# A change to a kernel

A Trainium2 kernel in raw Bass. Each change is traced through the code before it is run; then its result is given, and at the end why.

## The inputs

From the reference program:

~~~python
kernel_name = 'mk_macaron_d2_jaxref_r8_13ceb9'
~~~

The reference program's inputs, by name, type and shape:

~~~text
L0_attn_x: float32 [8, 256, 128]
L0_attn_w_qkv: float32 [384, 128]
L0_attn_b_qkv: float32 [384]
L0_attn_w_lepe: float32 [128, 1, 3]
L0_attn_b_lepe: float32 [128]
L0_ffn_router_w: float32 [64, 128]
L0_ffn_w_gate: float32 [64, 128, 96]
L0_ffn_w_up: float32 [64, 128, 96]
L0_ffn_w_down: float32 [64, 96, 128]
L0_ffn_ws_gate_up: float32 [128, 192]
L0_ffn_ws_down: float32 [96, 128]
L1_attn_Wq: float32 [128, 1024]
L1_attn_bq: float32 [1024]
L1_attn_Wk: float32 [128, 1024]
L1_attn_Wv: float32 [128, 1024]
L1_attn_Wproj: float32 [1024, 128]
L1_attn_bproj: float32 [128]
L1_attn_Wr: float32 [128, 160]
L1_attn_br: float32 [160]
L1_attn_b_nd: float32 [10, 128]
L1_ffn_Wg: float32 [128, 8]
L1_ffn_bg: float32 [8]
L1_ffn_W1: float32 [8, 128, 512]
L1_ffn_b1: float32 [8, 512]
L1_ffn_W2: float32 [8, 512, 128]
L1_ffn_b2: float32 [8, 128]
~~~

## The kernel

This version passes the check below. Parts that the changes do not touch are left out, as marked.

~~~python
from contextlib import ExitStack
import numpy as np
import concourse.bass as bass
from concourse import mybir
F32 = mybir.dt.float32
BF16 = mybir.dt.bfloat16
F16 = mybir.dt.float16
I32 = mybir.dt.int32
F32R = mybir.dt.float32r
ALU = mybir.AluOpType
ACT = mybir.ActivationFunctionType
AX = mybir.AxisListType
ds = bass.ds
P = 128
BATCH = 8
SEQ = 256
TOKENS = BATCH * SEQ
TILES = TOKENS // P
# ... lines 19 to 21 left out
E1, F1 = 8, 512
FC1 = F1 // P
H1, D1, NB1, SPAN = 16, 64, 10, 128
CH = H1 // 2
RH = 8
# ... lines 27 to 31 left out
    def on(self, ins):
        self.n += 1
        ins.then_inc(self.sem, 1)
        return self.n
class Core:
# ... lines 37 to 44 stand in the diff
        s = self.sem_ctx.enter_context(self.nc.semaphore(name))
        self.stage_sems.append(s)
        return s
    def indirect(self, totals):
        own = [(self.indirect_sems[i], self.indirect_counts[i]) for i in range(len(totals))]
        for i, n in enumerate(totals):
            self.indirect_counts[i] += n
        return own
    def wait_input(self, eng, q):
        eng.wait_ge(self.input_loaded[q], 16)
class Front:
    K, ROW, REGION = 2, 132, TOKENS
    group = 4
    groups = TILES // group
    SPANS = (slice(0, group), slice(group, TILES))
    ABSENT, TAKEN = -3.0e38, 3.0e38
    NOWHERE = 1 << 20
    PASSES = 2 * TOKENS // P + E1 - 1
    TILES_OUT = E1 * TOKENS // P + E1 - 1
    def __init__(self, core, name, ctx, w, fills):
        nc = core.nc
        sb = lambda n, s, d=F32: ctx.enter_context(nc.sbuf_tensor(f"{name}_{n}", s, d))
        sem = lambda n: core.sem(f"{name}_{n}")
        K, group = self.K, self.group
        self.core, self.w, self.fills = core, w, fills
        self.slots_dram = fills.slots_dram
        self.rows = sb("rows", [P, self.groups, K, group, self.ROW])
        self.xnT = sb("xnT", [P, group * P])
# ... lines 73 to 83 left out
        self.top = sb("top", [P, group, 8])
        self.repl = sb("repl", [P, group, 2 * E1])
        self.most = sb("most", [P, TILES])
        self.sel = sb("sel", [P, TILES, E1], BF16)
        self.run = sb("run", [P, self.groups + 1, E1], BF16)
# ... lines 89 to 91 left out
        self.both = sb("both", [P, TILES])
        self.where = sb("where", [P, K, TILES])
        self.slot = sb("slot", [P, K, TILES], I32)
# ... lines 95 to 105 left out
        self.numbered = sem("numbered")
        self.sel_ready = sem("sel_ready")
        self.run_ready = sem("run_ready")
        self.ranked = sem("ranked")
        self.slots_ready = sem("slots_ready")
# ... lines 111 to 117 stand in the diff
    def tiles(self, g):
        return slice(self.group * g, self.group * g + self.group)
    def fill(self, pool):
        pool.memset(self.logit[:, :, E1:2 * E1], self.ABSENT).then_inc(self.absent_filled, 1)
        pool.iota(self.offset[:, :], [[self.REGION, E1]], base=0, channel_multiplier=0,
                  allow_small_or_imprecise_dtypes=True).then_inc(self.offset_filled, 1)
    def number(self, pool, g):
        K, G = self.K, self.group
        rows = self.rows[:, g, :, :, :]
        pool.iota(rows[:, :, :, P:P + 1].rearrange("p k t n -> p k (t n)").bitcast(I32), [[1, K], [K, G]],
                  base=K * G * g, channel_multiplier=K * TILES).then_inc(self.numbered, 1)
        pool.memset(rows[:, :, :, P + 1:self.ROW], 0.0).then_inc(self.numbered, 1)
    def scatter(self, pool, g):
        for k in range(self.K):
            for t in range(self.group):
                at = self.slot[:, k, self.group * g + t:self.group * g + t + 1]
# ... lines 134 to 140 stand in the diff
            last = pe.transpose(out[:, P * t:P * t + P], self.rows[:, g, 0, t, 0:P], self.core.ident[:, :])
        return last
    def logits(self, pe, g, out):
        pe.wait_ge(self.loaded, 32)
        pe.wait_ge(self.xnT_ready, g + 1)
        for t in range(self.group):
# ... lines 147 to 149 left out
    def rank(self, pe, g, out):
        G, core = self.group, self.core
        flat = self.sel[:, self.tiles(g), :].rearrange("p t e -> p (t e)")
        each = lambda ap: ap.unsqueeze(1).to_broadcast([ap.shape[0], G, E1])
        pe.wait_ge(self.sel_ready, g + 1)
        pe.matmul(out[:, 0:G * E1], core.tri[:, :], flat, start=True, stop=False, skip_group_check=True)
        for d in range(1, G):
            pe.matmul(out[:, E1 * d:G * E1], core.ones[:, :], flat[:, 0:E1 * (G - d)], start=False, stop=False,
                      skip_group_check=True)
        if g:
            pe.wait_ge(self.run_ready, g)
            pe.matmul(out[:, 0:G * E1], core.ones[:, :], each(self.run[:, g, :]), start=False, stop=False,
                      skip_group_check=True)
        pe.wait_ge(self.offset_filled, 1)
        return pe.matmul(out[:, 0:G * E1], core.ones[0:1, :], each(self.offset[:, :]), start=False, stop=True,
                         skip_group_check=True)
    def route(self, dve, step, g, ps):
        K, G, tiles = self.K, self.group, self.tiles(g)
# ... lines 168 to 170 left out
        step(dve.tensor_tensor(self.logit[:, tiles, 0:E1], ps[:, 0:G * E1].rearrange("p (t e) -> p t e", e=E1),
                               self.bg[:, :].unsqueeze(1).to_broadcast([P, G, E1]), ALU.add))
# ... lines 173 to 176 left out
        step(dve.memset(self.top[:, :, K:8], self.ABSENT))
# ... lines 178 to 180 left out
        step(dve.tensor_scalar(self.sel[:, tiles, :], self.repl[:, :, 0:E1], 1.0e38, None, ALU.is_gt))
        dve.sem_inc(self.sel_ready, 1)
    def count(self, dve, step, g):
        if g:
            step(dve.tensor_reduce(self.new[:, :], self.sel[:, self.tiles(g), :].rearrange("p t e -> p e t"), AX.X,
                                   ALU.add))
            step(dve.tensor_tensor(self.run[:, g + 1, :], self.run[:, g, :], self.new[:, :], ALU.add))
        else:
            step(dve.tensor_reduce(self.new[:, :], self.sel[:, self.tiles(g), :].rearrange("p t e -> p e t"), AX.X,
                                   ALU.add))
            step(dve.tensor_copy(self.run[:, 1, :], self.new[:, :]))
        dve.sem_inc(self.run_ready, 1)
# ... lines 193 to 200 left out
    def deviation(self, act, h):
        if not h:
            act.activation(self.unused[:, 0:1], self.core.ones[:, 0:1], ACT.Sqrt)
        half = self.SPANS[h]
        act.wait_ge(self.var_ready, h + 1)
        act.activation(self.std[:, half], self.ve[:, half], ACT.Sqrt).then_inc(self.std_ready, 1)
    def statistics(self, dve, step, h):
        half = self.SPANS[h]
# ... lines 209 to 214 left out
        dve.tensor_scalar(self.ve[:, half], self.mean_var[:, half, 1], EPS, None, ALU.add).then_inc(self.var_ready, 1)
    def root(self, dve, step, h):
        half = self.SPANS[h]
# ... lines 218 to 236 left out
    def double(self, act, g):
        act.wait_ge(self.xn_ready, self.group * (g + 1))
        act.activation(self.rows[:, g, 1, :, 0:P], self.rows[:, g, 0, :, 0:P], ACT.Copy).then_inc(self.rows_doubled, 1)
class Early:
    GH = RH // 2
# ... lines 242 to 245 left out
        self.core = core
# ... lines 247 to 255 left out
        sb = lambda n, s, d=F32: ctx.enter_context(self.core.nc.sbuf_tensor(f"early_{n}", s, d))
# ... lines 257 to 266 left out
        sb = lambda n, s: ctx.enter_context(self.core.nc.sbuf_tensor(f"early_raw_{n}", s, F32))
# ... lines 268 to 277 left out
    def write_pads(self, sp):
        sp.wait_ge(self.pad_filled, 1)
        for s in range(2):
            for q in range(2):
                rows = self.z[s][q].ap().rearrange("(p h n) -> p h n", h=H1, n=ZW)
                for side in ((2 * SPAN,), (0, 2 * SPAN))[q]:
                    sp.dma_start(rows[:, :, side:side + SPAN],
                                 self.pad[:, :].unsqueeze(1).to_broadcast([P, H1, SPAN])).then_inc(self.pads_written, 16)
# ... lines 286 to 295 left out
    def sync(self, sp):
# ... lines 297 to 301 left out
        sp.dma_start(self.bp_row[:, :], w["bproj"].unsqueeze(0).to_broadcast([P, P])).then_inc(self.loaded, 16)
# ... lines 303 to 314 left out
    def rest(self, eng, i):
        raw, parts = self.cuts[i]
        if not i:
            eng.wait_ge(self.loaded, self.LOADS * 16)
            eng.tensor_scalar(self.bq[:, 1, :], self.bq[:, 0, :], -float(D1) ** -0.5, None, ALU.mult).then_inc(self.prepared, 1)
        eng.wait_ge(self.w_high, i + 1)
        rest_part(eng, parts[1], raw, parts[0]).then_inc(self.w_rest, 1)
class Ahead:
    def __init__(self, core):
        self.core = core
# ... lines 325 to 329 left out
        sb = lambda n, s, d=F32: ctx.enter_context(self.core.nc.sbuf_tensor(f"ahead_{n}", s, d))
# ... lines 331 to 347 left out
    def sync(self, sp):
        w = self.w
        sp.dma_start(self.bqkv[:, :, :], w["b_qkv"].unsqueeze(0).to_broadcast([P, 3, P])).then_inc(self.loaded, 16)
        sp.dma_start(self.wqkv[:, :, :], w["w_qkv"]).then_inc(self.loaded, 16)
        sp.dma_start(self.taps[:, :, :], w["w_lepe"].unsqueeze(0).to_broadcast([P, P, 3])).then_inc(self.loaded, 16)
        sp.dma_start(self.lepe_bias[:, :, :], w["b_lepe"].unsqueeze(0).to_broadcast([P, P, 1])).then_inc(self.loaded, 16)
        sp.dma_start(self.cos[:, :, :], w["rope_cos"]).then_inc(self.loaded, 16)
        sp.dma_start(self.sin[:, :, :], w["rope_sin"]).then_inc(self.loaded, 16)
    def step(self, pool, ins):
        pool.wait_ge(self.steps.sem, self.steps.on(ins))
    def constants(self, pool):
# ... lines 359 to 364 left out
        groups = self.head[:, :].rearrange("p (g j) -> p g j", j=HG)
# ... lines 366 to 392 left out
class Fills:
# ... lines 394 to 405 left out
    def sync(self, sp):
        sp.wait_ge(self.empty_filled, 2)
        source = self.empty[:, :, :].rearrange("p a n -> p (a n)").unsqueeze(1)
        for slots in self.slots:
            sp.dma_start(slots[1:1 + P * self.PER, :].rearrange("(p r a) n -> p r (a n)", p=P, a=self.ROWS),
                         source.to_broadcast([P, self.PER // self.ROWS, self.ROWS * Front.ROW])).then_inc(self.emptied, 16)
# ... lines 412 to 417 left out
def wait_sent(eng, sent, n):
    sem, before = sent
    eng.wait_ge(sem, before + n)
def bcast(ap, n):
    return ap.unsqueeze(len(ap.shape)).to_broadcast(list(ap.shape) + [n])
def constants(core):
    nc, ctx = core.nc, core.ctx
    core.x = ctx.enter_context(nc.sbuf_tensor("x", [P, TILES, P], F32))
    core.ident = ctx.enter_context(nc.sbuf_tensor("ident", [P, P], F32))
    core.identb = ctx.enter_context(nc.sbuf_tensor("identb", [P, P], BF16))
    core.tri = ctx.enter_context(nc.sbuf_tensor("tri", [P, P], BF16))
    core.before = ctx.enter_context(nc.sbuf_tensor("before", [P, P], BF16))
    core.ones = ctx.enter_context(nc.sbuf_tensor("ones", [P, P], BF16))
    core.psum = ctx.enter_context(nc.psum_tensor("psum", [P, 8, 512], F32))
    core.bank = [core.psum[:, i, :] for i in range(8)]
    core.const_filled = core.sem("const_filled")
    core.const_ready = core.sem("const_ready")
    def pool(eng):
# ... lines 436 to 439 left out
        eng.memset(core.ones[:, :], 1.0).then_inc(core.const_ready, 1)
# ... lines 441 to 449 left out
    def __init__(self, core, ctx, name, xn=None, padded=False):
        nc = core.nc
        self.core, self.padded = core, padded
        sb = lambda n, s, d=F32: ctx.enter_context(nc.sbuf_tensor(f"{name}_{n}", s, d))
# ... lines 454 to 475 left out
        def step(ins):
            dve.wait_ge(c.sem, c.on(ins))
# ... lines 478 to 523 left out
class QuarterNorm(LayerNorm):
    def __init__(self, core, ctx, name, banks, padded=False):
        super().__init__(core, ctx, name, padded=padded)
        nc = core.nc
        sb = lambda n: ctx.enter_context(nc.sbuf_tensor(f"{name}_{n}", [P, TILES], F32))
# ... lines 529 to 532 left out
    def step(self, dve, ins):
        dve.wait_ge(self.steps.sem, self.steps.on(ins))
# ... lines 535 to 538 left out
    def moments_of(self, dve, first, end):
        own = slice(first, end)
# ... lines 541 to 543 left out
        dve.tensor_scalar(self.ve[:, own], self.mean_var[:, own, 1], EPS, None, ALU.add).then_inc(self.var_ready, 1)
    def roots(self, dve, first, end, n):
        own = slice(first, end)
# ... lines 547 to 552 left out
    def guess(self, dve, first, end, n):
        own = slice(first, end)
        half, rstd = self.newton[:, own].bitcast(I32), self.rstd[:, own].bitcast(I32)
        dve.wait_ge(self.var_ready, n)
        self.step(dve, dve.tensor_scalar(half, self.ve[:, own].bitcast(I32), 1, None, ALU.logical_shift_right))
        self.step(dve, dve.tensor_scalar(rstd, half, -1.0, float(0x5F3759DF), ALU.mult, ALU.add))
    def refine(self, pool, step, first, end):
        own = slice(first, end)
        rstd, t, ve = self.rstd[:, own], self.newton[:, own], self.ve[:, own]
# ... lines 562 to 566 left out
    def shifts(self, dve, first, end):
        own = slice(first, end)
        dve.scalar_tensor_tensor(self.shift[:, own], self.mean_var[:, own, 0], -1.0, self.rstd[:, own], ALU.mult,
# ... lines 570 to 583 left out
    return pe.matmul(out, lhs[0], rhs[0], start=False, stop=stop)
def mixture_one(core, name, ctx, w):
    nc = core.nc
    sb = lambda n, s, d=F32: ctx.enter_context(nc.sbuf_tensor(f"{name}_{n}", s, d))
    bank = core.bank
# ... lines 589 to 599 stand in the diff
    FULL = TOKENS // SLOTS
    fill = sb("fill", [P, FULL])
    full = sb("full", [P, E1, FULL])
    cmp = sb("cmp", [P, E1, E1])
    tiles_of = sb("tiles_of", [P, E1])
    gap = sb("gap", [P, E1])
# ... lines 606 to 611 stand in the diff
    tile_sum = sb("tile_sum", [P, PASSES])
    tile_skip = sb("tile_skip", [P, PASSES])
    tile_at = sb("tile_at", [1, PASSES], I32)
    tile_expert = sb("tile_expert", [1, PASSES], I32)
    ex = sb("ex", [P, TILES, E1])
# ... lines 617 to 619 left out
    weight = sb("weight", [P, K, TILES])
    OUT, B2, B1 = F1, 2 * F1, 2 * F1 + P
    ALL = B1 + FC1
    w_all = sb("w_all", [P, E1, ALL])
    wt = [sb(f"wt{i}", [P, ALL]) for i in range(WBUF)]
    xin = sb("xin", [P, PASSES, ROW])
    xT = sb("xT", [P, 2, SLOTS])
    hT = sb("hT", [P, 2, FC1, SLOTS])
# ... lines 628 to 634 stand in the diff
    chain = sem("chain")
    counted = sem("counted")
    at_ready = sem("at_ready")
# ... lines 638 to 646 stand in the diff
    weight_ready = sem("weight_ready")
    x_loaded = [sem(f"x_loaded{i}") for i in range(len(GROUPS))]
    x_turned = sem("x_turned")
    xT_ready = sem("xT_ready")
    h_done = sem("h_done")
# ... lines 652 to 656 left out
    early = core.early if name == "f1" else None
    def sync(sp):
# ... lines 659 to 663 left out
        sp.dma_start(w_all[:, :, B2:B1], w["b2"].unsqueeze(0).to_broadcast([P, E1, P])).then_inc(w_loaded, 16)
        sp.dma_start(w_all[:, :, B1:ALL], w["b1"]).then_inc(w_loaded, 16)
        if early:
            early.sync(sp)
        regions = fr.slots_dram[1:1 + Front.TILES_OUT * SLOTS, :].rearrange("(a p) n -> p a n", p=P)
        def number(i):
            return sp.value_load(tile_at[0:1, i:i + 1], min_val=0, max_val=Front.TILES_OUT - 1)
        def read(first, end, numbers):
            for g, (a, b) in enumerate(GROUPS):
# ... lines 673 to 686 stand in the diff
        for q in range(4):
            sp.dma_start(back[:, 4 * q:4 * q + 4, :, :], rows_back[:, 4 * q:4 * q + 4, :, :]).then_inc(back_loaded[q], 16)
        if name == "g1":
            for q in range(4):
                sp.wait_ge(x_final, q + 1)
                sp.dma_start(core.out_rows[:, 4 * q:4 * q + 4, :], core.x[:, 4 * q:4 * q + 4, :]).then_inc(core.stored, 16)
    def gpsimd(pool):
        if early:
            early.gpsimd(pool)
        fr.fill(pool)
        for g in range(fr.groups):
            fr.number(pool, g)
        pool.memset(lower[:, :, :], 1.0).then_inc(lower_filled, 1)
        pool.iota(fill[:, :], [[SLOTS, FULL]], base=0, channel_multiplier=0,
                  allow_small_or_imprecise_dtypes=True).then_inc(lower_ready, 1)
        pool.iota(tile_number[:, :], [[1, PASSES]], base=0, channel_multiplier=0,
                  allow_small_or_imprecise_dtypes=True).then_inc(lower_ready, 1)
        pool.memset(taken[:, E1:E1 + 1], 0.0).then_inc(lower_ready, 1)
        pool.wait_ge(lower_filled, 1)
        pool.affine_select(out=lower[:, :, :], in_=lower[:, :, :], compare_op=ALU.is_gt, fill=0.0,
                           base=0, pattern=[[1, E1], [-1, E1]], channel_multiplier=0).then_inc(lower_ready, 1)
        fr.fills.wait(pool)
        pool.wait_ge(fr.numbered, 2 * fr.groups)
        for g in range(fr.groups):
# ... lines 711 to 713 left out
        for i in range(PASSES):
            pool.wait_ge(y_ready, i + 1)
            pool.indirect_dma_start(back_dram[:, :],
                                    bass.IndirectOffsetOnAxis(ap=xin[:, i, P:P + 1].bitcast(I32), axis=0),
                                    y[i % YBUF][:, :], None, bounds_check=K * TOKENS - 1,
                                    oob_is_err=False).then_inc(y_sent[i % YBUF][0], 16)
    def tensor(pe):
        def turned(g):
            fr.turn(pe, g, bank[g]).then_inc(fr.turned, 1)
        def logits(g):
# ... lines 724 to 732 stand in the diff
        turned(1)
        logits(1)
        rank(1)
        count(0)
        turned(2)
        logits(2)
# ... lines 739 to 746 stand in the diff
                pe.matmul(bank[3], core.ones[:, :], some, start=True, stop=True)
        warm()
        def turn(i):
            g = next(g for g, (_, end) in enumerate(GROUPS) if i < end)
            pe.wait_ge(x_loaded[g], 16 * (GROUPS[g][1] - GROUPS[g][0]))
            if i >= 2:
                pe.wait_ge(xT_ready, i - 1)
            else:
                pe.wait_ge(fr.slots_ready, 3 + i)
            pe.transpose(bank[6 + i % 2][:, 0:P], xin[:, i, 0:P], core.ident[:, :]).then_inc(x_turned, 1)
        def hidden(i):
# ... lines 758 to 761 left out
            for c in range(FC1):
                last = pe.matmul(bank[i % 2][:, P * c:P * c + P], wt[i % WBUF][:, P * c:P * c + P], xT[:, i % 2, :],
                                 start=True, stop=True)
            last.then_inc(h_done, 1)
        def down(i):
            if i >= 2:
                pe.wait_ge(y_ready, i - 1)
            for c in range(FC1):
                pe.wait_ge(relu_done, FC1 * i + c + 1)
                last = pe.matmul(bank[4 + i % 2][:, 0:P], hT[:, i % 2, c, :],
                                 wt[i % WBUF][:, OUT + P * c:OUT + P * c + P],
                                 start=(c == 0), stop=(c == FC1 - 1))
# ... lines 774 to 790 stand in the diff
            if g:
                act.wait_ge(fr.logits_done, g)
            act.activation(fr.xnT[:, :], bank[g], ACT.Copy).then_inc(fr.xnT_ready, 1)
        fr.deviation(act, 0)
# ... lines 795 to 803 left out
        if early:
            early.scalar(act)
        act.wait_ge(shifted, 1)
        act.activation(ex[:, :, :], ex[:, :, :], ACT.Exp).then_inc(exp_done, 1)
        for i in range(PASSES):
# ... lines 809 to 811 left out
            for c in range(FC1):
                act.activation(hT[:, i % 2, c, :], bank[i % 2][:, P * c:P * c + P], ACT.Relu,
                               bias=wt[i % WBUF][:, B1 + c:B1 + c + 1]).then_inc(relu_done, 1)
        act.wait_ge(weight_ready, 1)
        for q in (2, 3):
            act.wait_ge(back_loaded[q], 16)
            for k in range(K):
# ... lines 819 to 821 left out
    def vector(dve):
        c_ = Chain(chain)
        def step(ins):
            dve.wait_ge(c_.sem, c_.on(ins))
        def routes(g):
            dve.wait_ge(fr.logits_done, g + 1)
            fr.route(dve, step, g, bank[4 + g])
            fr.count(dve, step, g)
            dve.wait_ge(fr.ranked, g + 1)
            fr.places(dve, step, g, bank[4 + g])
        def ends(tiles):
            step(dve.tensor_tensor(cmp[:, :, :], lower[:, :, :], tiles.unsqueeze(1).to_broadcast([P, E1, E1]), ALU.mult))
            step(dve.tensor_reduce(first_tile[:, :], cmp[:, :, :], AX.X, ALU.add))
            step(dve.tensor_tensor(end_tile[:, :], first_tile[:, :], tiles, ALU.add))
        def places_in_list(first, n):
            own = slice(first, first + n)
            step(dve.tensor_tensor(tile_cmp[:, own, :], bcast(tile_number[:, 0:n], E1),
                                   end_tile[:, :].unsqueeze(1).to_broadcast([P, n, E1]), ALU.is_ge))
            dve.tensor_reduce(tile_sum[:, own], tile_cmp[:, own, :], AX.X, ALU.add)
            step(dve.tensor_tensor(tile_pick[:, own, :], tile_cmp[:, own, :],
                                   gap[:, :].unsqueeze(1).to_broadcast([P, n, E1]), ALU.mult))
            step(dve.tensor_reduce(tile_skip[:, own], tile_pick[:, own, :], AX.X, ALU.add))
        def whole_tiles():
            dve.wait_ge(counted, 1)
            dve.wait_ge(lower_ready, 4)
            step(dve.scalar_tensor_tensor(full[:, :, :], bcast(ps_count[0], FULL), float(1 - SLOTS),
                                          fill[:, :].unsqueeze(1).to_broadcast([P, E1, FULL]), ALU.add, ALU.is_gt))
            step(dve.tensor_reduce(tiles_of[:, :], full[:, :, :], AX.X, ALU.add))
            dve.tensor_scalar(gap[:, :], tiles_of[:, :], -1.0, float(FULL), ALU.mult, ALU.add)
            ends(tiles_of[:, :])
            places_in_list(0, FIRST)
            dve.tensor_copy(tile_expert[:, 0:FIRST], tile_sum[0:1, 0:FIRST]).then_inc(experts_ready, 1)
            dve.tensor_tensor(tile_at[:, 0:FIRST], tile_skip[0:1, 0:FIRST], tile_number[0:1, 0:FIRST],
# ... lines 855 to 875 stand in the diff
                dve.wait_ge(h_done, i - 1)
            dve.tensor_copy(xT[:, i % 2, :], bank[6 + i % 2][:, 0:SLOTS]).then_inc(xT_ready, 1)
        def y_out(i):
            dve.wait_ge(y_done, i + 1)
            if i >= YBUF:
                wait_sent(dve, y_sent[i % YBUF], 16 * (i // YBUF))
            dve.tensor_tensor(y[i % YBUF][:, :], bank[4 + i % 2][:, 0:P], wt[i % WBUF][:, B2:B1], ALU.add).then_inc(y_ready, 1)
        def expert_of(i):
            return dve.value_load(tile_expert[0:1, i:i + 1], min_val=0, max_val=E1 - 1)
        def take_weights(i, e):
            if i >= WBUF:
                dve.wait_ge(y_ready, i - WBUF + 1)
            dve.tensor_copy(wt[i % WBUF][:, :], w_all[:, ds(e, 1), :].rearrange("p a n -> p (a n)")).then_inc(copied, 1)
# ... lines 889 to 896 left out
        whole_tiles()
        dve.wait_ge(experts_ready, 1)
        dve.wait_ge(w_loaded, 16 * (2 * E1 + 2))
        for i in range(WBUF):
# ... lines 901 to 931 stand in the diff
        step(dve.tensor_reduce(den[:, :], ex[:, :, :], AX.X, ALU.add))
        step(dve.scalar_tensor_tensor(den[:, :], total[:, :], 1e-9, den[:, :], ALU.mult, ALU.add))
        step(dve.reciprocal(den[:, :], den[:, :]))
        step(dve.tensor_scalar(den[:, :], den[:, :], 0.5, None, ALU.mult))
        step(dve.tensor_tensor(ex[:, :, :], ex[:, :, :], bcast(den[:, :], E1), ALU.mult))
        for k in range(K):
            step(dve.tensor_tensor(part[:, :, :], fr.place[:, :, :], bcast(fr.where[:, k, :], E1), ALU.is_equal))
# ... lines 939 to 941 left out
        for q in range(2):
            dve.wait_ge(back_loaded[q], 16)
            for k in range(K):
# ... lines 945 to 949 left out
        for q in (2, 3):
            for k in range(K):
                dve.wait_ge(back_scaled, 4 * (K * (q - 2) + k + 1))
# ... lines 953 to 956 left out
def mixture_zero(core, name, ctx, w):
    nc = core.nc
    sb = lambda n, s, d=F32: ctx.enter_context(nc.sbuf_tensor(f"{name}_{n}", s, d))
    ln = LayerNorm(core, ctx, name)
    bank = core.bank
    PAIRS = E0 // 2
    WP = 4
# ... lines 964 to 968 left out
    HALF = CHUNKS // 2
# ... lines 970 to 977 left out
    number = sb("number", [P, 2, CAPACITY, WP], BF16)
# ... lines 979 to 996 left out
    count = sb("count", [1, 2], I32)
# ... lines 998 to 1004 left out
    PASS = 8
    PASSES = TILES // PASS
# ... lines 1007 to 1009 left out
    S16 = sb("S", [P, RING, BLOCK], F16)
    S = S16[:, :, :].bitcast(BF16)
# ... lines 1012 to 1042 left out
    counted = sem("counted")
# ... lines 1044 to 1088 left out
    def sync(sp):
# ... lines 1090 to 1092 left out
        sp.dma_start(number_loaded[:, :], w["slot_number"].unsqueeze(0).to_broadcast([P, CAPACITY])).then_inc(loaded, 16)
        for q in range(QUADS):
# ... lines 1095 to 1100 left out
            sp.dma_start(wd[s][:, :, :], w["down"][:, WE * q:WE * q + WE, :]).then_inc(w_loaded[s], 16)
    def gpsimd(pool):
# ... lines 1103 to 1109 left out
        pool.tensor_copy(wpart[:, :, :, 4], bcast(token[:, :], PAIRS)).then_inc(filled, 1)
# ... lines 1111 to 1126 left out
    def tensor(pe):
# ... lines 1128 to 1149 left out
        for h in range(2):
            first, end = 8 * h, 8 * h + 8
# ... lines 1152 to 1158 left out
        last.then_inc(counted, 1)
# ... lines 1160 to 1179 left out
        for half in range(2):
            if half:
                pe.sem_inc(s_used[half], RING)
# ... lines 1183 to 1189 left out
            with pe.Fori(0, n) as t:
                for k in range(HALF):
                    pe.wait_ge(s_made[half], t * HALF + (k + 1))
# ... lines 1193 to 1195 left out
                    first = (half * HALF + k) * WP
# ... lines 1197 to 1201 left out
                    last.then_inc(s_used[half], 1)
            close(bank[4]).then_inc(weighed, 1)
            for k in range(HALF):
                close(chunk_bank[half * HALF + k]).then_inc(gathered, 1)
# ... lines 1206 to 1226 left out
        def down(q):
            g = q // 2
            pe.wait_ge(hT_ready, q + 1)
            if q % 2 == 0:
                if g >= 2:
                    pe.wait_ge(ys_ready, g - 1)
                else:
                    pe.wait_ge(wslot_ready, 1)
            for j in range(2):
                for i in range(2):
                    at = P * (2 * (q % 2) + j)
                    last = pe.matmul(y_bank(g)[CAPACITY * i:CAPACITY * i + CAPACITY, at:at + P],
                                     hiddenT[:, q % 2, P * j + CAPACITY * i:P * j + CAPACITY * i + CAPACITY],
                                     wd[q % WSLOTS][:, 2 * j + i, :], start=True, stop=True)
            last.then_inc(y_done, 1)
# ... lines 1242 to 1286 left out
    def scalar(act):
# ... lines 1288 to 1337 left out
        with act.Fori(0, passes) as t:
            for i, (_, tiles) in enumerate(BACK):
# ... lines 1340 to 1343 left out
                own = slice(P * tiles.start, P * tiles.stop)
                g = tiles.start // 4
                copy(sums[:, own], sum_bank[g][:, own.start - BLOCK * g:own.stop - BLOCK * g]).then_inc(sums_ready, 1)
    def vector(dve):
        ln.vector(dve)
        c = Chain(chain)
        def step(ins):
            dve.wait_ge(c.sem, c.on(ins))
# ... lines 1352 to 1390 left out
        dve.tensor_tensor(over[:, :, :], top[:, :, :], bcast(most[:, :], TOP0), ALU.add).then_inc(over_ready, 1)
        cut_weights(0)
        dve.wait_ge(counted, 1)
# ... lines 1394 to 1421 left out
        def take_columns(half):
            dve.wait_ge(weighed, half + 1)
# ... lines 1424 to 1426 left out
        for half in range(2):
# ... lines 1428 to 1430 left out
            with dve.Fori(0, n) as t:
                for k in range(HALF):
                    dve.wait_ge(s_used[half], t * HALF + (k + 1))
                    make_chunk(t, half * HALF + k, S16[:, k, :]).then_inc(s_made[half], 1)
# ... lines 1435 to 1438 left out
        for i in range(2):
            own = slice(CAPACITY * i, CAPACITY * i + CAPACITY)
# ... lines 1441 to 1501 left out
HG = 4
VW = 32
def attention_zero(core, name, ctx, w):
    nc = core.nc
    sb = lambda n, s, d=F32: ctx.enter_context(nc.sbuf_tensor(f"{name}_{n}", s, d))
    sem = lambda n: core.sem(f"{name}_{n}")
    bank = core.bank
# ... lines 1509 to 1513 left out
    STEPS = H0 // 2
    GROUPS = H0 // HG
    LEAD = 3
# ... lines 1517 to 1563 left out
    FIRST, END = -STEPS - LEAD, BATCH * STEPS + 4
# ... lines 1565 to 1596 left out
    def rope(eng, b, step, heads):
        s, n = b % 2, heads.stop - heads.start
        split = lambda m: m[s][:, :, :].rearrange("p t (h d) -> p t h d", d=D0)[:, :, heads, :]
        src, turn, out = split(elu), split(rot), split(z)
# ... lines 1601 to 1607 left out
    def stacks(eng, b, step, heads):
        s, n = b % 2, heads.stop - heads.start
        q, k = (stack[s][:, a, :, heads, :] for a in range(2))
        full = [z[s][:, 2 * a:2 * a + 2, :].rearrange("p t (h d) -> p t h d", d=D0)[:, :, heads, :] for a in range(2)]
# ... lines 1612 to 1624 left out
        def step(ins):
            pool.wait_ge(c.sem, c.on(ins))
# ... lines 1627 to 1648 left out
    def tensor(pe):
# ... lines 1650 to 1665 left out
        def turn_stack(b, v):
# ... lines 1667 to 1674 left out
            for g in range(2):
                first = HG * (2 * (v // 2) + g)
# ... lines 1677 to 1782 left out
        some = core.tri[:, :].unsqueeze(1).to_broadcast([P, 4, P])
# ... lines 1784 to 1835 left out
    def scalar(act):
# ... lines 1837 to 1847 left out
        def take_stack(b, v):
# ... lines 1849 to 1852 left out
            first = 2 * (v // 2)
            copy(turned[b % NT][v % 2][:, first:first + 2, :].bitcast(F32R),
                 bank[i].rearrange("p (g n) -> p g n", n=SEQ)).then_inc(tk_ready, 1)
        def take_values(b):
            act.wait_ge(vc_done, b + 1)
            if b >= NT:
                act.wait_ge(pv_done, GROUPS * (b - NT + 1))
# ... lines 1860 to 1895 left out
    def vector(dve):
        c = Chain(chain)
        def step(ins):
            dve.wait_ge(c.sem, c.on(ins))
# ... lines 1900 to 1914 left out
        def split_maxima(b):
# ... lines 1916 to 1918 left out
            full = negmax[:, :, :].unsqueeze(2).to_broadcast([P, 2, 4, H0])
            dve.tensor_copy(mparts[:, :, :, 0:H0], full).then_inc(hi_ready, 1)
# ... lines 1921 to 1938 left out
        def finish(m):
# ... lines 1940 to 1946 left out
            dve.tensor_tensor(attn[:, :, :, :], o[:, :, :, 0:D0], bcast(rden[:, :, :], D0), ALU.mult).then_inc(o_read, 1)
# ... lines 1948 to 1996 left out
def attention_one(core, name, ctx, w):
    nc = core.nc
    sb = lambda n, s, d=F32: ctx.enter_context(nc.sbuf_tensor(f"{name}_{n}", s, d))
    ln = QuarterNorm(core, ctx, name, core.bank[0:4])
    bank = core.bank
    RSCALE = float(D1) ** -0.5
    GH, GROWS = Early.GH, Early.GROWS
# ... lines 2004 to 2007 left out
    early = core.early
    wq, wk, wv, wr, wp, bq, br, bp_row, bnd, z = (early.wq, early.wk, early.wv, early.wr, early.wp, early.bq, early.br,
                                                  early.bp_row, early.bnd, early.z)
    XS = 4
    xs = [sb(f"xs_{part}", [P, XS, SEQ]) for part in ("high", "rest")]
    RT = sb("RT", [P, 2, SEQ])
    G = sb("G", [P, 2, H1, SPAN])
# ... lines 2015 to 2022 left out
    SLOTS = 4
# ... lines 2024 to 2050 left out
    STEPS = ([("R", 0), ("QK", 0)], [("G", 0), ("G", 1), ("QK", 1)], [("G", 2), ("G", 3), ("QK", 2)],
             [("G", 4), ("G", 5), ("QK", 3)], [("G", 6), ("G", 7), ("QK", 4)],
             [("QK", 5), ("V", 0)], [("QK", 6), ("V", 1), ("V", 2)], [("QK", 7), ("V", 3)])
    FIRST = ([("R", 0)] + [("G", j) for j in range(4)] + [("QK", 0), ("QK", 1)] + [("G", j) for j in range(4, 8)]
             + [("QK", 2), ("V", 0), ("V", 1), ("V", 2), ("V", 3)] + [("QK", j) for j in range(3, 8)])
    QK_AHEAD = 10
    def pair_pieces(n):
        found = []
        for b in range(2, BATCH, 2):
            for j in range(CH):
                first = CH * b + 2 * j - QK_AHEAD
# ... lines 2062 to 2065 left out
    def in_step(n):
        b, u = n // CH, n % CH
        own = [(b + 1, k) for k in STEPS[u] if k[0] != "QK" or b == 0] if b + 1 < BATCH else []
# ... lines 2069 to 2076 left out
    def last_read(b):
        own = [k for k in pieces if k[0] == b and k[1][0] not in "GO"] + [k for k in pieces if k[0] == b - b % 2
# ... lines 2079 to 2093 left out
    def sync(sp):
        for b in range(BATCH):
            s = b % 2
            for c in range(2):
# ... lines 2098 to 2104 left out
                if b == 0 and c == 0:
                    core.early.wait_pads(sp)
# ... lines 2107 to 2112 left out
    def gpsimd(pool):
        pool.memset(RT[:, :, :], 0.0).then_inc(zeroed, 1)
        def split(b):
# ... lines 2116 to 2118 left out
            full, high, rest = ln.xnT[:, SEQ * b:SEQ * b + SEQ], xs[0][:, b % XS, :], xs[1][:, b % XS, :]
            high_part(pool.tensor_copy, high, full).then_inc(xs_high, 1)
            pool.wait_ge(xs_high, b + 1)
            rest_part(pool, rest, full, high).then_inc(xs_ready, 1)
        def add_bias(b):
            xb = core.x[:, 2 * b:2 * b + 2, :]
            pool.wait_ge(ln.xn_ready, 4 * (b // 2 + 1))
            pool.tensor_tensor(xb, xb, bp_row[:, :].unsqueeze(1).to_broadcast([P, 2, P]), ALU.add).then_inc(x_biased, 1)
        c = Chain(refined)
        def step(ins):
            pool.wait_ge(c.sem, c.on(ins))
# ... lines 2130 to 2137 left out
        pool.wait_ge(early.prepared, 1)
# ... lines 2139 to 2153 left out
    def tensor(pe):
        ln.turn_quarter(pe, 0)
        early.wait_split(pe)
        def piece(b, kind):
# ... lines 2158 to 2185 left out
            else:
                t, half = j // 2, j % 2
# ... lines 2188 to 2216 left out
        def turn(b, c):
            for i in range(2):
                n = b * H1 + 2 * c + i
                pe.wait_ge(pn_ready, n + 1)
                if n >= 2:
                    pe.wait_ge(pT_ready, n - 1)
                for j in range(3):
                    last = pe.transpose(bank[2 + i][:, P * j:P * j + P], pr[:, n % SLOTS, P * j:P * j + P],
                                        core.ident[:, :])
                last.then_inc(p_turned, 1)
# ... lines 2227 to 2275 left out
    def store_piece(eng, is_act, b, kind):
# ... lines 2277 to 2286 left out
        elif which == "G":
            c, q, half = j // 4, (j % 4) // 2, j % 2
            if b:
                eng.wait_ge(z_written[c], 32 * b)
            first = RH * c + GH * half
            last = copy(G[:, q, first:first + GH, :], out.rearrange("p (h n) -> p h n", n=SPAN))
        elif which == "QK":
            own = (slice(None), chunk(b, j), s, slice(None))
# ... lines 2295 to 2307 left out
        else:
            t, half = j // 2, j % 2
# ... lines 2310 to 2315 left out
    def scalar(act):
# ... lines 2317 to 2319 left out
        def probabilities(n):
            o = n % SLOTS
            act.wait_ge(l_ready, n + 1)
            if n >= SLOTS:
                act.wait_ge(p_turned, n - SLOTS + 1)
# ... lines 2325 to 2356 left out
    def vector(dve):
# ... lines 2358 to 2365 left out
        def logits(b, h):
# ... lines 2367 to 2369 left out
            if n >= SLOTS:
                dve.wait_ge(p_ready, n - SLOTS + 1)
# ... lines 2372 to 2378 left out
        def invert(b, h):
            n = b * H1 + h
            dve.wait_ge(p_ready, n + 1)
            if POOL_NORMALISES and n >= SLOTS:
                dve.wait_ge(pn_ready, n - SLOTS + 1)
            dve.reciprocal(rinv[:, n % SLOTS, :], sums[:, n % SLOTS, :]).then_inc(inv_ready, 1)
# ... lines 2385 to 2409 left out
        core = Core(nc, ctx)
        core.out_rows = out.rearrange("(t p) d -> p t d", p=P)
# ... lines 2412 to 2414 left out
        core.fills = {name: OneFill(fills, i) for i, name in enumerate(("f1", "g1"))}
        core.early = Early(core)
        core.ahead = Ahead(core)
# ... lines 2418 to 2488 left out
    step = np.exp(np.arange(0, D0, 2, dtype=np.float32) * np.float32(-np.log(10000.0) / D0))
# ... lines 2490 to 2525 left out
~~~

## The check

Each version is built for the chip and then run in the instruction-level simulator with its race detector on. The run must end, and the outputs must be finite and agree with the reference within bounds. A version can fail by a data race, a semaphore race, a deadlock, NaN or inf, wrong values, a read of memory that it has not written, or a refusal by the build. The simulator fills memory that was never written with NaN and refuses most reads of bytes that still belong to an earlier tile.

## Change 1, to the kernel above

~~~diff
--- before.py
+++ after.py
@@ -37,8 +37,8 @@
     def __init__(self, nc, ctx):
         self.nc, self.ctx, self.sem_ctx = nc, ctx, ctx
         self.stage_sems = []
-        self.indirect_sems = [ctx.enter_context(nc.semaphore(f"indirect{i}")) for i in range(12)]
-        self.indirect_counts = [0] * 12
+        self.indirect_sems = [ctx.enter_context(nc.semaphore(f"indirect{i}")) for i in range(14)]
+        self.indirect_counts = [0] * 14
         self.input_loaded = [ctx.enter_context(nc.semaphore(f"input_loaded{q}")) for q in range(4)]
         self.stored = ctx.enter_context(nc.semaphore("stored"))
     def sem(self, name):
@@ -111,7 +111,7 @@
         self.rows_doubled = sem("rows_doubled")
     def expect(self, sent):
         self.rows_sent = sent
-    HALF_SENT = 16 * K * TILES // 2
+    GROUP_SENT = 16 * K * group
     def load(self, sp):
         sp.dma_start(self.wg[:, :], self.w["Wg"]).then_inc(self.loaded, 16)
         sp.dma_start(self.bg[:, :], self.w["bg"].unsqueeze(0).to_broadcast([P, E1])).then_inc(self.loaded, 16)
@@ -134,7 +134,7 @@
                 pool.indirect_dma_start(self.slots_dram[:, :], bass.IndirectOffsetOnAxis(ap=at, axis=0),
                                         self.rows[:, g, k, t, :], None,
                                         bounds_check=E1 * self.REGION, oob_is_err=False).then_inc(
-                                            self.rows_sent[g // 2][0], 16)
+                                            self.rows_sent[g][0], 16)
     def turn(self, pe, g, out):
         pe.wait_ge(self.xn_ready, self.group * (g + 1))
         for t in range(self.group):
@@ -589,11 +589,15 @@
     K = Front.K
     SLOTS = P
     PASSES, ROW = Front.PASSES, Front.ROW
-    FIRST = -(-(K * TOKENS // 2 - E1 * (SLOTS - 1)) // SLOTS)
+    GROUPS_READ = (2, 3, Front.groups)
+    FIRST, SECOND = (-(-(K * TOKENS * g // Front.groups - E1 * (SLOTS - 1)) // SLOTS) for g in GROUPS_READ[0:2])
+    WAVES = ((0, FIRST), (FIRST, SECOND), (SECOND, PASSES))
+    PARTS_AT = (20, 23, 26, 29)
     YBUF = 10
     WBUF = 3
-    GROUPS = ((0, 1), (1, 2), (2, 4), (4, FIRST), (FIRST, FIRST + 1), (FIRST + 1, FIRST + 3), (FIRST + 3, FIRST + 6),
-              (FIRST + 6, FIRST + 12), (FIRST + 12, FIRST + 20), (FIRST + 20, PASSES))
+    GROUPS = ((0, 1), (1, 2), (2, 4), (4, FIRST), (FIRST, FIRST + 1), (FIRST + 1, FIRST + 3), (FIRST + 3, SECOND),
+              (SECOND, SECOND + 1), (SECOND + 1, SECOND + 3), (SECOND + 3, SECOND + 6), (SECOND + 6, SECOND + 13),
+              (SECOND + 13, PASSES))
     EARLY, WARM = 14, 8
     fr = Front(core, name, ctx, w, core.fills[name])
     lower = sb("lower", [P, E1, E1])
@@ -606,6 +610,7 @@
     first_tile = sb("first_tile", [P, E1])
     end_tile = sb("end_tile", [P, E1])
     taken = sb("taken", [P, E1 + 1])
+    own_taken = sb("own_taken", [P, E1])
     tile_number = sb("tile_number", [P, PASSES])
     tile_cmp = sb("tile_cmp", [P, PASSES, E1])
     tile_pick = sb("tile_pick", [P, PASSES, E1])
@@ -628,7 +633,7 @@
     y = [sb(f"y{i}", [P, P]) for i in range(YBUF)]
     back = sb("back", [P, TILES, K, P])
     back_dram = nc.dram_tensor(f"{name}_back_dram", [K * TOKENS, P], F32)
-    ps_count = [bank[0][:, 0:E1], bank[2][:, 0:E1]]
+    ps_count = [bank[0][:, 0:E1], bank[2][:, 0:E1], bank[2][:, E1:2 * E1]]
     sem = lambda n: core.sem(f"{name}_{n}")
     lower_filled = sem("lower_filled")
     lower_ready = sem("lower_ready")
@@ -638,9 +643,9 @@
     experts_ready = sem("experts_ready")
     shifted = sem("shifted")
     exp_done = sem("exp_done")
-    first_sent, second_sent, *y_sent = core.indirect([Front.HALF_SENT] * 2 +
-                                                     [16 * len(range(s, PASSES, YBUF)) for s in range(YBUF)])
-    fr.expect([first_sent, second_sent])
+    all_sent = core.indirect([Front.GROUP_SENT] * fr.groups + [16 * len(range(s, PASSES, YBUF)) for s in range(YBUF)])
+    group_sent, y_sent = all_sent[:fr.groups], all_sent[fr.groups:]
+    fr.expect(group_sent)
     w_loaded = sem("w_loaded")
     copied = sem("copied")
     back_scaled = sem("back_scaled")
@@ -673,14 +678,12 @@
                 for i in range(max(a, first), min(b, end)):
                     at = numbers[i - first] if i - first < len(numbers) else number(i)
                     sp.dma_start(xin[:, i:i + 1, :], regions[:, ds(at, 1), :]).then_inc(x_loaded[g], 16)
-        sp.wait_ge(at_ready, 1)
-        numbers = [number(i) for i in range(FIRST)]
-        wait_sent(sp, first_sent, Front.HALF_SENT)
-        read(0, FIRST, numbers)
-        sp.wait_ge(at_ready, 2)
-        numbers = [number(i) for i in range(FIRST, FIRST + EARLY)]
-        wait_sent(sp, second_sent, Front.HALF_SENT)
-        read(FIRST, PASSES, numbers)
+        for v, (first, end) in enumerate(WAVES):
+            sp.wait_ge(at_ready, v + 1)
+            numbers = [number(i) for i in range(first, min(end, first + EARLY))]
+            for g in range(GROUPS_READ[v - 1] if v else 0, GROUPS_READ[v]):
+                wait_sent(sp, group_sent[g], Front.GROUP_SENT)
+            read(first, end, numbers)
         for s in range(YBUF):
             wait_sent(sp, y_sent[s], 16 * len(range(s, PASSES, YBUF)))
         rows_back = back_dram[:, :].rearrange("(p t k) d -> p t k d", p=P, k=K)
@@ -724,9 +727,9 @@
             fr.logits(pe, g, bank[4 + g]).then_inc(fr.logits_done, 1)
         def rank(g):
             fr.rank(pe, g, bank[4 + g]).then_inc(fr.ranked, 1)
-        def count(half):
-            pe.wait_ge(fr.run_ready, 2 * half + 2)
-            pe.matmul(ps_count[half], core.ones[:, :], fr.run[:, 2 * half + 2, :], start=True, stop=True).then_inc(counted, 1)
+        def count(v):
+            pe.wait_ge(fr.run_ready, GROUPS_READ[v])
+            pe.matmul(ps_count[v], core.ones[:, :], fr.run[:, GROUPS_READ[v], :], start=True, stop=True).then_inc(counted, 1)
         turned(0)
         logits(0)
         rank(0)
@@ -739,8 +742,9 @@
         turned(3)
         rank(2)
         logits(3)
+        count(1)
         rank(3)
-        count(1)
+        count(2)
         some = core.tri[:, :].unsqueeze(1).to_broadcast([P, 4, P])
         def warm():
             for _ in range(WARM):
@@ -774,17 +778,12 @@
             last.then_inc(y_done, 1)
         turn(0)
         for i in range(PASSES):
-            last_of_wave = i + 1 in (FIRST, PASSES)
-            if not last_of_wave:
+            if i + 1 < PASSES:
                 turn(i + 1)
             hidden(i)
-            if i not in (0, FIRST):
+            if i:
                 down(i - 1)
-            if last_of_wave:
-                down(i)
-                if i + 1 < PASSES:
-                    warm()
-                    turn(i + 1)
+        down(PASSES - 1)
     def scalar(act):
         def take(g):
             act.wait_ge(fr.turned, g + 1)
@@ -855,21 +854,28 @@
                               ALU.add).then_inc(at_ready, 1)
             step(dve.tensor_scalar(first_tile[:, :], first_tile[:, :], -1.0, float(FIRST), ALU.mult, ALU.add))
             step(dve.scalar_tensor_tensor(taken[:, 0:E1], first_tile[:, :], 0.0, tiles_of[:, :], ALU.max, ALU.min))
-        def other_tiles():
-            n, own = PASSES - FIRST, slice(FIRST, PASSES)
-            dve.wait_ge(counted, 2)
-            step(dve.tensor_tensor(full[:, :, :], bcast(ps_count[1], FULL),
-                                   fill[:, :].unsqueeze(1).to_broadcast([P, E1, FULL]), ALU.is_gt))
+        def more_tiles(v):
+            dve.wait_ge(counted, v + 1)
+            short = float(1 - SLOTS if v + 1 < len(WAVES) else 0)
+            step(dve.scalar_tensor_tensor(full[:, :, :], bcast(ps_count[v], FULL), short,
+                                          fill[:, :].unsqueeze(1).to_broadcast([P, E1, FULL]), ALU.add, ALU.is_gt))
             step(dve.tensor_reduce(tiles_of[:, :], full[:, :, :], AX.X, ALU.add))
             step(dve.scalar_tensor_tensor(gap[:, :], tiles_of[:, :], -1.0, taken[:, 1:E1 + 1], ALU.mult, ALU.add))
             step(dve.tensor_scalar(gap[:, :], gap[:, :], float(FULL), None, ALU.add))
             step(dve.tensor_tensor(tiles_of[:, :], tiles_of[:, :], taken[:, 0:E1], ALU.subtract))
-            ends(tiles_of[:, :])
-            places_in_list(FIRST, n)
-            step(dve.tensor_scalar(tile_sum[:, own], tile_sum[:, own], float(E1 - 1), None, ALU.min))
+        def numbers(v):
+            first, end = WAVES[v]
+            own = slice(first, end)
+            if v + 1 == len(WAVES):
+                step(dve.tensor_scalar(tile_sum[:, own], tile_sum[:, own], float(E1 - 1), None, ALU.min))
             dve.tensor_copy(tile_expert[:, own], tile_sum[0:1, own]).then_inc(experts_ready, 1)
-            dve.scalar_tensor_tensor(tile_at[:, own], tile_skip[0:1, own], taken[0:1, 0:1], tile_number[0:1, 0:n],
+            dve.scalar_tensor_tensor(tile_at[:, own], tile_skip[0:1, own], taken[0:1, 0:1], tile_number[0:1, 0:end - first],
                                      ALU.add, ALU.add).then_inc(at_ready, 1)
+        def take_second():
+            dve.wait_ge(at_ready, 2)
+            step(dve.tensor_scalar(first_tile[:, :], first_tile[:, :], -1.0, float(SECOND - FIRST), ALU.mult, ALU.add))
+            step(dve.scalar_tensor_tensor(own_taken[:, :], first_tile[:, :], 0.0, tiles_of[:, :], ALU.max, ALU.min))
+            step(dve.tensor_tensor(taken[:, 0:E1], taken[:, 0:E1], own_taken[:, :], ALU.add))
         def xT_out(i):
             dve.wait_ge(x_turned, i + 1)
             if i >= 2:
@@ -901,31 +907,39 @@
             take_weights(i, expert_of(i))
         routes(2)
         routes(3)
-        other_tiles()
         dve.tensor_tensor(ex[:, :, :], fr.logit[:, :, 0:E1], bcast(fr.most[:, :], E1), ALU.subtract).then_inc(shifted, 1)
-        dve.wait_ge(experts_ready, 2)
-        if early:
-            early.rest(dve, 0)
-            early.rest(dve, 1)
+        more_tiles(1)
+        ends(tiles_of[:, :])
         ahead = expert_of(WBUF)
         xT_out(0)
         for i in range(PASSES):
-            last_of_wave = i + 1 in (FIRST, PASSES)
-            if not last_of_wave:
+            if i + 1 < PASSES:
                 xT_out(i + 1)
-            if i not in (0, FIRST):
+            if i:
                 y_out(i - 1)
             if i >= 1 and i - 1 + WBUF < PASSES:
                 take_weights(i - 1 + WBUF, ahead)
+                if i + WBUF == FIRST:
+                    dve.wait_ge(experts_ready, 2)
+                if i + WBUF == SECOND:
+                    dve.wait_ge(experts_ready, 3)
                 if i + WBUF < PASSES:
                     ahead = expert_of(i + WBUF)
-            if last_of_wave:
-                y_out(i)
-                if i + 1 < PASSES:
-                    if early:
-                        early.rest(dve, 2)
-                        early.rest(dve, 3)
-                    xT_out(i + 1)
+            if i == 0:
+                places_in_list(FIRST, SECOND - FIRST)
+                numbers(1)
+                take_second()
+            if i == 2:
+                more_tiles(2)
+            if i == 3:
+                ends(tiles_of[:, :])
+            if i == 4:
+                places_in_list(SECOND, PASSES - SECOND)
+            if i == 5:
+                numbers(2)
+            if early and i in PARTS_AT:
+                early.rest(dve, PARTS_AT.index(i))
+        y_out(PASSES - 1)
         dve.wait_ge(exp_done, 1)
         step(dve.tensor_reduce(total[:, :], ex[:, :, :], AX.X, ALU.add))
         step(dve.tensor_tensor(ex[:, :, :], ex[:, :, :], fr.sel[:, :, :], ALU.mult))
~~~

### Trace

1. Hunks in order.
 - Core: indirect semaphores 12→14.
 - Front: `GROUP_SENT = 16 * K * group` = 128; scatter increments `rows_sent[g]`.
 - Constants: FIRST, SECOND, WAVES, PARTS_AT, twelve GROUPS (two more `x_loaded`).
 - New SBUF `own_taken` [P, 8]; new `ps_count[2] = bank[2][:, 8:16]`.
 - `all_sent` is split into `group_sent` and `y_sent`.
 - sync: three waves.
 - PE: `count(v)` three times; the loop loses its wave boundary and second warm.
 - DVE: `more_tiles`, `numbers`, `take_second`; the loop interleaves them and moves `early.rest`.

2. Constants. TOKENS = 2048, K = 2, groups = 4. FIRST = ceil((2048-1016)/128) = 9; SECOND = ceil((3072-1016)/128) = 17; PASSES = 32+7 = 39. GROUPS are (0,1),(1,2),(2,4),(4,9),(9,10),(10,12),(12,17),(17,18),(18,20),(20,23),(23,30),(30,39). They cover 0..38 and break at 9 and 17, so each `x_loaded[g]` receives exactly 16·(b-a).

3. Are the indirect counts right? `indirect` gets 4+10 = 14 totals, matching 14 semaphores. Group g scatters 2·4 = 8 DMAs of 16, total 128 = GROUP_SENT. The second stage adds its `before` per index. These agree.

4. sync. v=0 waits `at_ready` 1 and groups 0, 1, then reads 0..8. v=1 waits 2 and group 2, then reads 9..16. v=2 waits 3 and group 3, then loads 14 numbers ahead (17..30) and the rest as it reads. Three groups guarantee at least 17 full tiles, so wave 1 reads only full tiles whose rows have been waited for.

5. Tile arithmetic. The wanted gap is FULL - own[e] + taken[e+1] - taken[e], with own = tiles_of - taken. That gives FULL - tiles_of + taken[e+1], which `more_tiles` forms before it subtracts `taken`. With short = -127, count-127 > 128j means tile j is full; with 0.0 a partial tile counts. In the last wave, entries past the end give at most 128 + (21-15) = 134, the limit TILES_OUT-1 = 134. Wave 1 has at least 8 own tiles for its 8 entries, so omitting the min there is sound.

6. Can `taken` change under a reader? `numbers(1)` reads `taken[0:1, 0:1]` into `tile_at`; `take_second` opens with `dve.wait_ge(at_ready, 2)`, then updates `own_taken` and `taken` through `step`. `more_tiles(2)` at i=2 follows on the same queue. `end_tile` and `gap` from before the loop survive to `places_in_list` at i=0; those from i=2 and 3 survive to i=4.

7. Loop deadlock? DVE needs tile 9 turned at i=8 (`xT_out(9)`); `numbers(1)` ran at i=0. It needs tile 17 at i=16; `numbers(2)` ran at i=5. `expert_of(9)` falls at i=6 behind `experts_ready` 2, and `expert_of(17)` at i=14 behind 3. PE trip i does turn(i+1), hidden(i), down(i-1); DVE does xT_out(i+1), y_out(i-1). Trip 8 is now like any middle trip: turn(9) waits `xT_ready` 8, and `xT_out(9)` waits `h_done` 8. The last trip skips the turn, and `down(38)` and `y_out(38)` follow. No cycle.

8. `early.rest` now comes at 20, 23, 26 and 29. Parts 0 and 1 previously ran before the loop. Could ACT's `early.scalar` wait on them? Its lines are left out, so this stays undecided. The `shifted` operation moves earlier, and the route and count steps preceding it remain.

9. PE preamble. `count(1)` waits `run_ready` 3, set by routes(2); `rank(2)` is already ahead of it, so routes(2) is not blocked. Bank 2 earlier held turned(2); `logits(2)` waited `xnT_ready` 3, so ACT's read is finished. `count(1)` is safe there.

10. Next is `count(2)`: `pe.wait_ge(fr.run_ready, 4)`, then a matmul into `bank[2][:, 8:16]`. DVE reads `ps_count[1]`, `bank[2][:, 0:8]`, in `more_tiles(1)`, behind `dve.wait_ge(counted, v + 1)` = 2. Does anything order this read against that write? The value 2 is reached by `count(1)`. `run_ready` 4 comes from `fr.count` inside routes(3), before `more_tiles(1)`, so PE may start `count(2)` without that read having happened.

11. Could another wait order the write first? routes(3) waits `ranked` 4, but `rank(3)` precedes `count(2)` on PE, so it covers nothing after. The `shifted` operation has no wait on PE. The first DVE wait for `counted` 3 is in `more_tiles(2)` at i=2. Nor does `count(2)` wait for the read. The pair is unordered both ways.

12. Do disjoint columns excuse it? The bytes differ (0..31 and 32..63 of the bank), on the same partitions. The Trainium skill's PSUM page says a TensorE write and a VectorE read in one bank and quadrant collide even at disjoint columns, and asks for semaphore guarding by bank. Before the change, bank 2 had one count and DVE waited for it; the only other count was in bank 0. The conflict is therefore new.

13. How near are the two in time? After `run_ready` 4 DVE still has the places steps and the `shifted` operation, while PE has one small matmul. In a usual schedule the write finishes first; no semaphore makes it so.

14. Remaining places. The read of `ps_count[2]` at i=2 waits `counted` 3, and the loop uses banks 0, 1, 4..7, so it is ordered. `scalar_tensor_tensor` takes only one PSUM input. `own_taken` adds 32 bytes per partition. The semaphore total cannot be formed from the printed lines.

15. Weighing: arithmetic, DMA counts and loop order close. The one open fault is step 10: the `count(2)` write to bank 2 against DVE's `ps_count[1]` read. The forecast is a PSUM bank conflict reported as a data race. The main doubt is whether the detector judges by order or by actual overlap, since the usual timing separates the two.

Verdict before the run: it fails with a data race (chance of passing: 39 in 100).

### Result

The version failed with a data race.

~~~text
PsumBankConflict: PSUM bank conflict (core 0): DVE READ(psum) and the earlier PE WRITE(psum) both use PSUM bank 2, partitions 0-31, and nothing orders them: the earlier instruction is PE instruction #2814 and engine DVE is only synchronized with PE instructions through #2813.
Prior Instruction I-6465 :  PE Matmult wait:S[f1_run_ready]>=4 out=[dt.float32@psum_set+1032:[[4096, 128], [1, 8]]] in=[dt.bfloat16@f1_run_set+32:[[40, 128], [1, 8]], dt.bfloat16@ones_set:[[128, 128], [1, 128]]] start_tensor_calc=True stop_tensor_calc=True tile_size=(128, 128) tile_position=(0, 0)  update:S[f1_counted]++1
Current Instruction I-15728 : DVE TensorScalarPtr wait:S[f1_counted]>=2 out=[dt.float32@f1_full_set:[[128, 128], [1, 128]]] in=[dt.float32@psum_set+1024:[[4096, 128], [1, 8], [0, 16]], -127, dt.float32@f1_fill_set:[[16, 128], [0, 8], [1, 16]]] op0=AluOpType.add reverse0=False op1=AluOpType.is_gt reverse1=False apply_transpose=False is_tensor_scalar_addr=False is_scalar_tensor_tensor=True is_tensor_tensor_scan=False negate_second_output=False  update:S[f1_chain]++1
~~~

## Trying a fix

Step 10 found it: PE I-6465 is `count(2)` (`f1_run_ready` >= 4, `psum_set+1032`), DVE I-15728 the `more_tiles(1)` read at +1024 behind `f1_counted` >= 2. Both count reads must follow the last bank 2 write; `run_ready` 4 precedes `more_tiles(1)`, so waiting for three counts cannot deadlock.

~~~diff
--- before.py
+++ after.py
@@ -856,5 +856,5 @@
             step(dve.scalar_tensor_tensor(taken[:, 0:E1], first_tile[:, :], 0.0, tiles_of[:, :], ALU.max, ALU.min))
         def more_tiles(v):
-            dve.wait_ge(counted, v + 1)
+            dve.wait_ge(counted, len(WAVES))
             short = float(1 - SLOTS if v + 1 < len(WAVES) else 0)
             step(dve.scalar_tensor_tensor(full[:, :, :], bcast(ps_count[v], FULL), short,
~~~

DVE now reads bank 2 only after `counted` 3, so both count writes are complete, and the columns of `ps_count[1]` are untouched by `count(2)`. PE reaches `count(2)` with `ranked` 4 and `run_ready` 4 given inside `routes(3)`, so no cycle forms. No space or semaphore is added. What remains is a second fault hidden by the first, likeliest around the moved `early.rest` calls or the interleaved lists; the printed order there appears sound. Chance of passing: 84 in 100.

The patched version passed the check.

The pass confirms that the patch cures the fault: the wait orders both bank 2 writes before the read. It was not run on a chip. It gives up letting that read precede `count(2)`. `ps_count[1]` in bank 0, columns 8:16, is another place, not run; there `hidden(0)`, which writes bank 0, would have to follow the read, and its waits are in left-out lines.

"must follow" is too strong: holding `count(2)` behind the first read would also order them. The forecast's "`ranked` 4 and `run_ready` 4 given inside `routes(3)`" is half false: PE's `rank(3)` gives `ranked` 4, and `routes(3)` waits for it.

## Why change 1 failed

The deciding rule comes from the message, and the PSUM page of the Trainium skill agrees: two engines in one bank and quadrant need ordering even at disjoint columns.

Before the change, bank 2 held a single count, and DVE waited for it.

On a chip an overlap would raise `PSUM_COLLISION`. Whether the two ever overlap is not run; DVE has the places steps and the `shifted` operation still to do.

The trace in hindsight. Steps 10 to 12 decided it.

Step 4 is false in one order: "v=2 waits 3 and group 3, then loads 14 numbers ahead". The code loads `numbers` right after the `at_ready` wait, before `wait_sent`; 17..30 is right.

Step 8 rested on left-out lines. Step 13's usual timing is an estimate; its remark that no semaphore enforces the order is what counted. The doubt in step 15 is settled: the checker judged by order. The patched version, which keeps the rest of the change, settles the simulator check for the moved `early.rest` and the semaphore total.

To carry over. When a change adds a matmul result to a PSUM bank and 32-partition quadrant that another engine still accesses, check that a wait orders the new write against that access, one way or the other, even at disjoint columns. A wait that counts only the first write does not cover the second.
